# A change to a kernel

A Trainium2 kernel in raw Bass. Each change is traced through the code before it is run; then its result is given, and at the end why.

## The inputs

From the reference program:

~~~python
kernel_name = 'mk_conv_seq_d2_conv_nchw512_r2_df1198'
~~~

The reference program's inputs, by name, type and shape:

~~~text
x: float32 [4, 256, 32, 32]
L0_conv_wq: float32 [256, 256]
L0_conv_wk: float32 [256, 256]
L0_conv_wv: float32 [256, 256]
L0_conv_dw_kernel: float32 [768, 1, 5, 5]
L0_conv_pw_kernel: float32 [768, 8, 1, 1]
L0_conv_proj_kernel: float32 [256, 512, 1, 1]
L0_conv_bn_gamma: float32 [256]
L0_conv_bn_beta: float32 [256]
L0_conv_bn_mean: float32 [256]
L0_conv_bn_var: float32 [256]
L1_conv_f_w: float32 [256, 256]
L1_conv_f_b: float32 [256]
L1_conv_g_w: float32 [256, 256]
L1_conv_g_b: float32 [256]
L1_conv_h_w: float32 [256, 256]
L1_conv_h_b: float32 [256]
L1_conv_o_w: float32 [256, 256]
L1_conv_o_b: float32 [256]
~~~

## The kernel

This version passes the check below. Parts that the changes do not touch are left out, as marked.

~~~python
from contextlib import ExitStack
import numpy as np
import concourse.bass as bass
from concourse import mybir
ALU = mybir.AluOpType
ACT = mybir.ActivationFunctionType
AX = mybir.AxisListType
F32 = mybir.dt.float32
F32R = mybir.dt.float32r
P = 128
B = 4
C = 256
SIDE = 32
N = SIDE * SIDE
CK = C // P
HALF = N // 2
NB = N // P
D = 8
HEADS = C // D
HPT = P // D
TILES = 3 * CK
TAPS = 5
PAD = TAPS // 2
ROW = SIDE + PAD
IMG = (SIDE + 2 * PAD) * ROW + PAD
IMG += -IMG % 4
KV0 = PAD * ROW
RB = -(-SIDE * ROW // P)
SCW = P + 1
ROW_BUFS = 3
PT_BUFS = 2
ATT_EPS = 1e-15
BN_EPS = 1e-5
NORM_EPS = 1e-5
NTAPS = TAPS * TAPS
MIDDLE = NTAPS // 2
TAP_ORDER = [MIDDLE] + [i for i in range(NTAPS) if i not in (MIDDLE, MIDDLE + 1)] + [MIDDLE + 1]
DVE_TILES = (2, 3, 0, 1)
POOL_TILES = (4, 5)
SHARED_TILE = 1
LATE = 10
SHARED_TAPS = 7
PROD_BUFS = 3
KV_TILES = (2, 4, 5, 3)
Q_TILES = (0, 1)
PE_TILE, PE_SHARED_TILE = 5, 0
PE_SHARED_TAPS = 10
PE_TAPS = [(PE_TILE, i) for i in range(NTAPS)] + [(PE_SHARED_TILE, i) for i in range(PE_SHARED_TAPS)]
PE_SHARED_END = (PE_SHARED_TILE, PE_SHARED_TAPS)
SHARED_AT = 32
CARRY = 18
def pool_order(taps):
    own = [(t, i) for i in range(NTAPS) for t in POOL_TILES]
    for i in range(SHARED_TAPS):
        own.insert(SHARED_AT + 2 * i, (SHARED_TILE, LATE + i))
    return [tap for tap in own if tap in taps]
LATE_SEQ = [(SHARED_TILE, i) for i in range(LATE)]
ALL_TAPS = [(t, i) for t in range(TILES) for i in range(NTAPS)]
POOL_SEQ = pool_order(ALL_TAPS)
FIRST_POOL_SEQ = pool_order([tap for tap in ALL_TAPS if tap not in PE_TAPS])
DVE_SEQ = [(t, i) for t in DVE_TILES for i in range(NTAPS) if (t, i) not in POOL_SEQ + LATE_SEQ]
DVE_TAPS, PRODUCTS = len(DVE_SEQ), len(POOL_SEQ)
KV_TAPS = sum(t not in Q_TILES for t, _ in DVE_SEQ)
assert DVE_SEQ.index(PE_SHARED_END) < DVE_TAPS - CARRY
POOL_STARTS = [(t, 0) for t in POOL_TILES] + [(SHARED_TILE, LATE)]
ADD_SEQ = [tap for tap in POOL_SEQ if tap not in POOL_STARTS]
FIRST_ADD_SEQ = [tap for tap in FIRST_POOL_SEQ if tap not in POOL_STARTS]
POOL_ADDS = len(ADD_SEQ)
TAPS_SCORES_PW, TAPS_DEN_PW, TAPS_SCORES_RAW, TAPS_DEN_RAW = 10, 4, 1, 0
TAPS_Q_PW = (2, 3)
TAPS_PROJ = (0, 1, 0, 0, 0, 0, 1, 2)
TAPS_HT = (0, 2, 0, 2)
TAPS_FOLD = (1, 0)
TAPS_T = (0, 2, 0, 1)
TAPS_Q_RAW = (0, 1)
TAPS_MAX = (2, 2, 2, 2, 2, 2, 0, 1, 0, 0)
TAPS_ATT = (0, 0, 4, 4, 2, 2, 3, 5, 2, 1)
LATES_PWKV = (2, 1, 0, 1, 0, 1, 0, 0)
LATES_RAWKV = (3, 0, 0, 1, 6, 4, 5, 1)
PRODUCTS_RAWKV = (0, 0, 0, 1, 0, 1, 0, 0)
PRODUCTS_PWQ = 2
PRODUCTS_RAWQ = (0, 0, 1, 1)
PRODUCTS_KVT = (0, 0, 1, 0, 0, 1, 1, 1, 2)
PRODUCTS_MB = 3
PRODUCTS_X1 = (2, 1, 2, 0)
PRODUCTS_X1T = (0, 2, 1, 0)
PRODUCTS_FOLD = 1
PRODUCTS_T = (1, 2, 0, 3)
PRODUCTS_EXP = (2, 3, 4, 1, 1, 2, 1, 0, 0, 1)
PRODUCTS_ATT = (1, 2, 2, 1, 1, 4, 3, 5, 0, 3)
RSTD_AT = (15, 15)
FIRST_TAPS = 65
FIRST_WEIGHTS = 24
FIRST_PRODUCTS_RAWKV = (0, 0, 0, 1, 2, 0, 0, 2)
FIRST_PRODUCTS_KVT = (0, 1, 0, 0, 0, 0, 0, 0, 0)
FIRST_PRODUCTS_RAWQ = (0, 0, 0, 2)
FIRST_PRODUCTS_CONV = (10, 7, 6)
FIRST_PRODUCTS_M = 18
A_BANKS = 4
D_BANKS = 2
A_RAWKV, A_RAWQ, A_KVT, A_PWQ, A_PWKV, A_X1T = 2 * len(KV_TILES), 2 * len(Q_TILES), RB, 2 * CK, NB, NB // 2
A_CONV = 2
D_BC, D_PROJ, D_T, D_HT = 2 * CK, 2 * CK, 2 * CK, NB // 2
UNITS = [(0, 0), (1, 0), (0, 1), (1, 1)]
QUARTERS = 4
QUARTER = N // QUARTERS
KD_STEP = HEADS + HPT
E_PAIR, T_PAIR = 0, 2
STORES = 4
def conv_seq_kernel(nc, x, wqkv, dw, pw, proj, bn, fgw, hw, ow, l1b, masks, out):
    with ExitStack() as ctx:
        def sb(name, shape, dt=F32):
            return ctx.enter_context(nc.sbuf_tensor(name, shape, dt))
        def sem(name):
            return ctx.enter_context(nc.semaphore(name))
        x_in = sb("x_in", [P, CK, N])
        hi = sb("hi", [P, CK, N], F32R)
        lo = sb("lo", [P, CK, N], F32R)
        t_hi = sb("t_hi", [P, CK, N], F32R)
        t_lo = sb("t_lo", [P, CK, N], F32R)
        raw = sb("raw", [P, TILES, IMG])
        conv = sb("conv", [P, TILES, N])
        rows = sb("rows", [P, ROW_BUFS, N])
        q_raw = sb("q_raw", [P, 2, CK, N])
        prod = sb("prod", [P, PROD_BUFS, N])
        pt = sb("pt", [P, PT_BUFS, NB, P])
        kt = sb("kt", [P, RB, C])
        vt = sb("vt", [P, RB, CK, SCW + 1])
        x1 = sb("x1", [P, CK, N])
        x1_t = sb("x1_t", [P, NB, C])
        ht = sb("ht", [P, NB, C])
        wqkv_hi = sb("wqkv_hi", [P, CK, TILES * P], F32R)
        wqkv_lo = sb("wqkv_lo", [P, CK, TILES * P], F32R)
        fg = sb("fg", [P, CK, C])
        fold_hi = sb("fold_hi", [P, CK, C], F32R)
        fold_lo = sb("fold_lo", [P, CK, C], F32R)
        pw_sb = sb("pw_sb", [P, TILES, P])
        proj_sb = sb("proj_sb", [P, 2 * CK, C])
        dw_sb = sb("dw_sb", [P, TILES, NTAPS])
        oh_w = sb("oh_w", [P, CK, C])
        mask_sb = sb("mask_sb", [P, 2 * P + HPT + CK * P])
        bn_sb = sb("bn_sb", [P, 4, CK])
        l1b_sb = sb("l1b_sb", [P, 4, CK])
        small = sb("small", [P, 16, 8])
        oh_b = sb("oh_b", [P, C])
        s_masked = sb("s_masked", [P, CK, P])
        s_t = sb("s_t", [P, CK, P])
        kd = sb("kd", [P, CK * KD_STEP])
        mb = sb("mb", [P, 2 * CK, C])
        den = sb("den", [P, QUARTER])
        stats = sb("stats", [P, CK, 2, 6])
        mv = sb("mv", [P, CK, 2])
        row_c = sb("row_c", [P, NB])
        late = rows[:, CK, :]
        qp = rows[:, 0:CK, :]
        ident = mask_sb[:, 0:P]
        mask_blk = mask_sb[:, P:2 * P]
        mask_head = mask_sb[:, 2 * P:2 * P + HPT]
        head_rows = mask_sb[:, 2 * P + HPT:].rearrange("p (h m) -> p h m", h=CK)
        raw_img = raw[:, :, 0:(SIDE + 2 * PAD) * ROW].rearrange("p t (y x) -> p t y x", x=ROW)
        wqkv_st = conv[:, 0:2, :].rearrange("p a n -> p (a n)")[:, 0:CK * TILES * P].rearrange(
            "p (k m) -> p k m", k=CK)
        fg_st = conv[:, 2, :].rearrange("p (w k m) -> p w k m", w=2, k=CK)
        hw_st = conv[:, 3, 0:CK * C].rearrange("p (k m) -> p k m", k=CK)
        ow_st = conv[:, 3, CK * C:].rearrange("p (k m) -> p k m", k=CK)
        gamma, beta, mean, var = (bn_sb[:, i, :] for i in range(4))
        f_b, g_b, h_b, o_b = (l1b_sb[:, i, :] for i in range(4))
        bn_ve, bn_scale, bn_shift, minus_half = (small[:, i, 0:CK] for i in range(4))
        neg_max, row_sum, row_rcp = (small[:, i, :] for i in (5, 6, 7))
        u_b, row_v, row_c0 = small[:, 11, 0:CK], small[:, 11, CK:2 * CK], small[:, 11, 2 * CK:2 * CK + 1]
        rstd_mean, rstd_v, rstd_mean_v, t_b = (small[:, i, 0:CK] for i in range(12, 16))
        ones = small[:, 4, 0:1]
        stat_ve, stat_rstd = (small[:, i, 0:CK] for i in (8, 9))
        bn_tmp = small[:, 10, 0:CK]
        ps = ctx.enter_context(nc.psum_tensor("ps", [P, 8, 512], F32))
        acc = ps[:, 6:8, :].rearrange("p a n -> p (a n)").rearrange("p (y x) -> p y x", x=SIDE)
        qkv_loaded = sem("qkv_loaded")
        conv_loaded = sem("conv_loaded")
        w_loaded = sem("w_loaded")
        x_loaded = sem("x_loaded")
        res_loaded = sem("res_loaded")
        stored = sem("stored")
        weights_hi = sem("weights_hi")
        weights_lo = sem("weights_lo")
        constants_set = sem("constants_set")
        images_cleared = sem("images_cleared")
        bn_ve_ready = sem("bn_ve_ready")
        bn_rstd_ready = sem("bn_rstd_ready")
        bn_ready = sem("bn_ready")
        diagonals_ready = sem("diagonals_ready")
        oh_full = sem("oh_full")
        oh_w_ready = sem("oh_w_ready")
        fg_full = sem("fg_full")
        fg_ready = sem("fg_ready")
        vec_full = sem("vec_full")
        vec_ready = sem("vec_ready")
        hi_ready = sem("hi_ready")
        lo_ready = sem("lo_ready")
        a_full = sem("a_full")
        a_free = sem("a_free")
        d_full = sem("d_full")
        d_free = sem("d_free")
        den_ready = sem("den_ready")
        bc_part = sem("bc_part")
        conv_dve = sem("conv_dve")
        prod_ready = sem("prod_ready")
        conv_pool = sem("conv_pool")
        dve_step = sem("dve_step")
        res_biased = sem("res_biased")
        var_ready = sem("var_ready")
        rstd_ready = sem("rstd_ready")
        x1_ready = sem("x1_ready")
        x1_hi = sem("x1_hi")
        stat_products = sem("stat_products")
        fold_ready = sem("fold_ready")
        fold_hi_ready = sem("fold_hi_ready")
        t_hi_ready = sem("t_hi_ready")
        e_full = sem("e_full")
        row_max = sem("row_max")
        max_ready = sem("max_ready")
        exp_done = sem("exp_done")
        rcp_ready = sem("rcp_ready")
        t_full = sem("t_full")
        t_free = sem("t_free")
        CONV_LOADS, W_LOADS = 16 * 3, 16 * 6
        A_AT, D_AT = {}, {}
        def lay_out(table, units, b, at):
            for name, n in units:
                table[name, b] = at
                at += n
            return at
        a_end = lay_out(A_AT, [("raw_kv", A_RAWKV), ("kvt", A_KVT), ("raw_q", A_RAWQ), ("conv", A_CONV),
                               ("conv_shared", A_CONV), ("st_raw", 1), ("mb_raw", 1)], 0, 0)
        d_end = lay_out(D_AT, [("sc_raw", 1), ("den_raw", 1), ("bc_raw", D_BC)], 0, 0)
        A_FIRST, D_FIRST = a_end, d_end
        for b_ in range(B):
            nx = b_ + 1 < B
            a_end = lay_out(A_AT, [("pwkv", A_PWKV)], b_, a_end)
            a_end = lay_out(A_AT, [("raw_kv", A_RAWKV * nx)], b_ + 1, a_end)
            a_end = lay_out(A_AT, [("pwq", A_PWQ), ("st_pw", 1)], b_, a_end)
            a_end = lay_out(A_AT, [("raw_q", A_RAWQ * nx), ("kvt", A_KVT * nx)], b_ + 1, a_end)
            a_end = lay_out(A_AT, [("mb_pw", 1)], b_, a_end)
            a_end = lay_out(A_AT, [("st_raw", nx), ("mb_raw", nx)], b_ + 1, a_end)
            a_end = lay_out(A_AT, [("x1t", A_X1T)], b_, a_end)
            d_end = lay_out(D_AT, [("sc_pw", 1), ("den_pw", 1), ("bc_pw", D_BC)], b_, d_end)
            d_end = lay_out(D_AT, [("sc_raw", nx)], b_ + 1, d_end)
            d_end = lay_out(D_AT, [("proj", D_PROJ), ("ht", D_HT), ("fold", 1), ("row", 1), ("t", D_T)], b_, d_end)
            d_end = lay_out(D_AT, [("den_raw", nx), ("bc_raw", D_BC * nx)], b_ + 1, d_end)
            d_end = lay_out(D_AT, [("v", NB)], b_, d_end)
        def dve_count(b, n):
            return DVE_TAPS * b + n
        def product_count(b, n):
            return len(FIRST_POOL_SEQ) + (PRODUCTS + LATE) * b - PRODUCTS + n
        def add_count(b, n):
            return len(FIRST_ADD_SEQ) + (POOL_ADDS + LATE - 1) * b - POOL_ADDS + n
        def late_product_count(b, n):
            return product_count(b, PRODUCTS) + n
        def late_add_count(b, n):
            return add_count(b, POOL_ADDS) + n
        def a_bank(slot):
            return ps[:, slot % A_BANKS, :]
        def d_bank(slot):
            return ps[:, 4 + slot % D_BANKS, :]
        def split_lo(engine, b):
            for h in range(2):
                engine.wait_ge(hi_ready, 2 * b + h + 1)
                cols = slice(h * HALF, (h + 1) * HALF)
                engine.tensor_tensor(lo[:, :, cols], x_in[:, :, cols], hi[:, :, cols].bitcast(F32),
                                     ALU.subtract).then_inc(lo_ready, 1)
        def shift(i):
            return TAP_ORDER[i] // TAPS - PAD, TAP_ORDER[i] % TAPS - PAD
        def weight(t, i):
            return dw_sb[:, t, TAP_ORDER[i]:TAP_ORDER[i] + 1]
        def tap_view(t, i):
            dy, dx = shift(i)
            o = (PAD + dy) * ROW + PAD + dx
            return raw[:, t, o:o + SIDE * ROW].rearrange("p (y x) -> p y x", x=ROW)[:, :, 0:SIDE]
        def image_drained(b, t):
            return (A_AT["raw_q", b] + 2 * (Q_TILES.index(t) + 1) if t in Q_TILES
                    else A_AT["raw_kv", b] + 2 * (KV_TILES.index(t) + 1))
        def conv_read(b, t):
            return A_AT["pwq", b] + A_PWQ if t in Q_TILES else A_AT["pwkv", b] + A_PWKV
        def inner(image, i):
            dy, dx = shift(i)
            return image[:, max(0, -dy):SIDE - max(0, dy), max(0, -dx):SIDE - max(0, dx)]
        def square(image):
            return image.rearrange("p (y x) -> p y x", x=SIDE)
        def diagonal(t, i):
            n = PE_TAPS.index((t, i))
            for buffer in (conv[:, PE_SHARED_TILE, :], ht[:, 0:4, :].rearrange("p a c -> p (a c)"),
                           ht[:, 4:8, :].rearrange("p a c -> p (a c)"), x1[:, 0, :], x1[:, 1, :]):
                if n < N // P:
                    return buffer[:, n * P:(n + 1) * P]
                n -= N // P
        block = ctx.enter_context(nc.Block())
        @block.sync
        def _(sp):
            def load_x(b):
                sp.dma_start(x_in[:], x[b]).then_inc(x_loaded, 16)
            def load_residual(b):
                sp.dma_start(x1[:], x[b]).then_inc(res_loaded, 16)
            sp.dma_start(wqkv_st, wqkv).then_inc(qkv_loaded, 16)
            load_x(0)
            sp.dma_start(mask_sb[:], masks).then_inc(conv_loaded, 16)
            sp.dma_start(dw_sb[:], dw).then_inc(conv_loaded, 16)
            sp.dma_start(bn_sb[:], bn).then_inc(conv_loaded, 16)
            sp.dma_start(l1b_sb[:], l1b).then_inc(w_loaded, 16)
            sp.dma_start(fg_st, fgw).then_inc(w_loaded, 16)
            sp.dma_start(hw_st, hw).then_inc(w_loaded, 16)
            sp.dma_start(ow_st, ow).then_inc(w_loaded, 16)
            sp.dma_start(pw_sb[:], pw).then_inc(w_loaded, 16)
            sp.dma_start(proj_sb[:], proj).then_inc(w_loaded, 16)
            sp.wait_ge(lo_ready, 2)
            load_x(1)
            sp.wait_ge(a_free, A_FIRST)
            load_residual(0)
            for b in range(B):
                if b + 2 < B:
                    sp.wait_ge(lo_ready, 2 * (b + 2))
                    load_x(b + 2)
                if b + 1 < B:
                    sp.wait_ge(d_full, D_AT["row", b] + 1)
                    load_residual(b + 1)
                for q in range(STORES):
                    blocks = slice(q * NB // STORES, (q + 1) * NB // STORES)
                    sp.wait_ge(d_free, D_AT["v", b] + (q + 1) * NB // STORES)
                    sp.dma_start(out[b][:, blocks, :], x1_t[:, blocks, :]).then_inc(stored, 16)
            sp.wait_ge(stored, 16 * STORES * B)
        @block.tensor
        def _(pe):
            def a_slot(slot):
                if slot >= A_BANKS:
                    pe.wait_ge(a_free, slot - A_BANKS + 1)
                return a_bank(slot)
            def d_slot(slot):
                if slot >= D_BANKS:
                    pe.wait_ge(d_free, slot - D_BANKS + 1)
                return d_bank(slot)
            def split_product(dst, terms, before_lo=lambda: None):
                for k, (lh, ll, rh, rl) in enumerate(terms):
                    pe.matmul(dst, lh, rh, start=(k == 0), stop=False)
                    pe.matmul(dst, ll, rh, start=False, stop=False)
                before_lo()
                for k, (lh, ll, rh, rl) in enumerate(terms):
                    mm = pe.matmul(dst, lh, rl, start=False, stop=(k == len(terms) - 1))
                return mm
            def raw_qkv(b, slot, tiles):
                for u in range(2 * len(tiles)):
                    t, h = tiles[u // 2], u % 2
                    if u < 2:
                        pe.wait_ge(lo_ready, 2 * b + h + 1)
                    cols = slice(h * HALF, (h + 1) * HALF)
                    split_product(a_slot(slot + u), [
                        (wqkv_hi[:, k, t * P:(t + 1) * P], wqkv_lo[:, k, t * P:(t + 1) * P],
                         hi[:, k, cols], lo[:, k, cols]) for k in range(CK)]).then_inc(a_full, 1)
            def kv_transposes(b):
                pe.wait_ge(a_free, A_AT["raw_kv", b] + A_RAWKV)
                for j in range(A_KVT):
                    dst = a_slot(A_AT["kvt", b] + j)
                    for t in range(CK, TILES):
                        c0 = (t - CK) * P
                        mm = pe.transpose(dst[:, c0:c0 + P], raw[:, t, KV0 + j * P:KV0 + (j + 1) * P], ident)
                    mm.then_inc(a_full, 1)
            def diagonal_conv(slot, t, taps):
                for h in range(A_CONV):
                    bank = a_slot(slot + h)
                    for i in range(taps):
                        dst, view = square(bank), tap_view(t, i)
                        y0, y1 = h * SIDE // 2, (h + 1) * SIDE // 2
                        if i > 0:
                            dy, dx = shift(i)
                            y0, y1 = max(y0, -dy), min(y1, SIDE - dy)
                            x0, x_end = max(0, -dx), SIDE - max(0, dx)
                            dst = dst[:, y0 - h * SIDE // 2:y1 - h * SIDE // 2, x0:x_end]
                            view = view[:, y0:y1, x0:x_end]
                        else:
                            view = view[:, y0:y1, :]
                        mm = pe.matmul(dst, diagonal(t, i), view, start=(i == 0), stop=(i == taps - 1))
                    mm.then_inc(a_full, 1)
            def scores(slot, kv_done, blocks):
                pe.wait_ge(a_free, kv_done)
                dst = d_slot(slot)
                for h in range(CK):
                    for j in range(blocks):
                        mm = pe.matmul(dst[:, h * C:h * C + SCW], kt[:, j, h * P:(h + 1) * P],
                                       vt[:, j, h, 0:SCW], start=(j == 0), stop=(j == blocks - 1))
                mm.then_inc(d_full, 1)
            def score_transposes(slot, scores_slot):
                pe.wait_ge(d_free, scores_slot + 1)
                dst = a_slot(slot)
                for h in range(CK):
                    mm = pe.transpose(dst[:, h * P:(h + 1) * P], s_masked[:, h, :], ident)
                mm.then_inc(a_full, 1)
            def denominators(slot, scores_slot, q, q_done):
                pe.wait_ge(d_free, scores_slot + 1)
                pe.wait_ge(a_free, q_done)
                dst = d_slot(slot)
                for h in range(CK):
                    for g in range(QUARTERS):
                        mm = pe.matmul(dst[HEADS * g:HEADS * (g + 1), 0:QUARTER], kd[:, HEADS * h:HEADS * (h + 1)],
                                       q[:, h, g * QUARTER:(g + 1) * QUARTER], start=(h == 0), stop=(h == CK - 1))
                mm.then_inc(d_full, 1)
            def fused_weights(slot, st_slot, kind):
                pe.wait_ge(a_free, st_slot + 1)
                dst = a_slot(slot)
                for h in range(CK):
                    mm = pe.matmul(dst[:, h * C:(h + 1) * C], s_t[:, h, :], proj_sb[:, CK * kind + h, :],
                                   start=True, stop=True)
                mm.then_inc(a_full, 1)
            def spread_denominators(slot, dens, h):
                pe.wait_ge(den_ready, dens)
                banks = [d_slot(slot + 2 * h + i) for i in range(2)]
                for i in range(2):
# ... lines 414 to 420 left out
                    if i == 0:
                        mm.then_inc(bc_part, 1)
                mm.then_inc(d_full, 2)
            def energy(b, i):
                if i > 0:
                    pe.wait_ge(exp_done, NB * b + i)
                q = slice(i * P, (i + 1) * P)
                steps = [(t_hi[:, k, q], m[:, k]) for k in range(CK) for m in (hi, lo)]
                steps += [(t_lo[:, k, q], hi[:, k]) for k in range(CK)]
                for s, (lhs, m) in enumerate(steps):
                    for h in range(2):
                        mm = pe.matmul(ps[:, E_PAIR + h, :], lhs, m[:, h * HALF:(h + 1) * HALF],
                                       start=(s == 0), stop=(s == len(steps) - 1))
                mm.then_inc(e_full, 1)
            def p_transposes(b, i):
                pe.wait_ge(exp_done, NB * b + i + 1)
                for u in range(2):
                    if i > 0:
                        pe.wait_ge(t_free, 16 * b + 2 * (i - 1) + u + 1)
                    for j in range(4):
                        key = (4 * u + j) * P
                        mm = pe.transpose(ps[:, T_PAIR + u, j * P:(j + 1) * P], rows[:, i % ROW_BUFS, key:key + P],
                                          ident)
                    mm.then_inc(t_full, 1)
            def values(b, i):
                pe.wait_ge(t_free, 16 * b + 2 * (i + 1))
                dst = d_slot(D_AT["v", b] + i)
                for j in range(NB):
                    mm = pe.matmul(dst[:, 0:C], pt[:, i % PT_BUFS, j, :], ht[:, j, :],
                                   start=(j == 0), stop=(j == NB - 1))
                mm.then_inc(d_full, 1)
            def output_weights(b, u):
                pe.wait_ge(x1_hi, D_PROJ * b + (CK if u < D_HT // 2 else D_PROJ))
                dst = d_slot(D_AT["ht", b] + u)
                for i in range(2):
                    n = slice((2 * u + i) * P, (2 * u + i + 1) * P)
                    for k in range(CK):
                        mm = pe.matmul(dst[:, i * C:(i + 1) * C], x1[:, k, n], oh_w[:, k, :],
                                       start=(k == 0), stop=(k == CK - 1))
                mm.then_inc(d_full, 1)
            def body(b):
                with_next = b + 1 < B
# ... lines 463 to 474 left out
                for i in range(A_PWQ):
                    t, h = i // 2, i % 2
                    cols = slice(h * HALF, (h + 1) * HALF)
                    dst = a_slot(A_AT["pwq", b] + i)
                    if i == 0:
                        pe.wait_ge(conv_dve, dve_count(b, DVE_TAPS))
                    mm = pe.matmul(dst, pw_sb[:, t, :], conv[:, t, cols], start=True, stop=(t != SHARED_TILE))
                    if t == SHARED_TILE:
                        if h == 0:
                            pe.wait_ge(conv_pool, late_add_count(b, LATE - 1))
                        mm = pe.matmul(dst, pw_sb[:, t, :], late[:, cols], start=False, stop=True)
                    mm.then_inc(a_full, 1)
                score_transposes(A_AT["st_pw", b], D_AT["sc_pw", b])
# ... lines 488 to 499 left out
                for u, (c, h) in enumerate(UNITS):
                    dst = d_slot(D_AT["proj", b] + u)
                    for k in range(2 * CK):
                        q = q_raw[:, b % 2] if k < CK else qp
                        mm = pe.matmul(dst, mb[:, k, c * P:(c + 1) * P], q[:, k % CK, h * HALF:(h + 1) * HALF],
                                       start=(k == 0), stop=(k == 2 * CK - 1))
                    mm.then_inc(d_full, 1)
                if with_next:
                    score_transposes(A_AT["st_raw", b + 1], D_AT["sc_raw", b + 1])
# ... lines 509 to 513 left out
                output_weights(b, 3)
                pe.wait_ge(x1_hi, D_PROJ * (b + 1))
                for u in range(A_X1T):
                    dst = a_slot(A_AT["x1t", b] + u)
# ... lines 518 to 523 left out
                for c in range(CK):
                    pe.wait_ge(rstd_ready, CK * b + c + 1)
                    for k in range(CK):
                        mm = pe.matmul(dst[:, k * C + c * P:k * C + (c + 1) * P],
                                       stat_rstd[:, c:c + 1].to_broadcast([P, P]), ident, start=True, stop=True)
                mm.then_inc(d_full, 1)
                dst = d_slot(D_AT["row", b])
                pe.wait_ge(stat_products, b + 1)
# ... lines 532 to 538 left out
                for i in range(NB):
                    for k in range(CK):
                        mm = pe.matmul(dst[:, i:i + 1], x1[:, k, i * P:(i + 1) * P], rstd_v[:, k:k + 1],
                                       start=(k == 0), stop=(k == CK - 1))
                mm.then_inc(d_full, 1)
                pe.wait_ge(d_free, D_AT["fold", b] + 1)
                for u, (c, h) in enumerate(UNITS):
                    cols, m = slice(h * HALF, (h + 1) * HALF), slice(c * P, (c + 1) * P)
                    split_product(d_slot(D_AT["t", b] + u),
                                  [(fold_hi[:, k, m], fold_lo[:, k, m], hi[:, k, cols], lo[:, k, cols])
                                   for k in range(CK)]).then_inc(d_full, 1)
                if with_next:
                    denominators(D_AT["den_raw", b + 1], D_AT["sc_raw", b + 1], q_raw[:, (b + 1) % 2],
                                 A_AT["raw_q", b + 1] + A_RAWQ)
                pe.wait_ge(a_free, A_AT["x1t", b] + A_X1T)
# ... lines 554 to 561 left out
                for i in range(2, NB):
                    if i == NB // 2:
                        pe.wait_ge(d_free, D_AT["t", b] + D_T)
                    energy(b, i)
                    p_transposes(b, i - 1)
                    values(b, i - 2)
                p_transposes(b, NB - 1)
                values(b, NB - 2)
                values(b, NB - 1)
                pe.wait_ge(t_free, 16 * (b + 1))
            pe.wait_ge(weights_lo, 1)
            raw_qkv(0, A_AT["raw_kv", 0], KV_TILES)
            pe.wait_ge(w_loaded, W_LOADS)
            for m in range(CK):
                for k in range(CK):
                    mm = pe.matmul(ps[:, 4, m * C:(m + 1) * C], hw_st[:, k, m * P:(m + 1) * P], ow_st[:, k, :],
                                   start=(k == 0), stop=(k == CK - 1))
            mm.then_inc(oh_full, 1)
            for m in range(CK):
                for k in range(CK):
                    mm = pe.matmul(ps[:, 5, m * C:(m + 1) * C], fg_st[:, 0, k, m * P:(m + 1) * P], fg_st[:, 1, k, :],
                                   start=(k == 0), stop=(k == CK - 1))
            mm.then_inc(fg_full, 1)
            pe.wait_ge(oh_w_ready, 1)
            for m in range(CK):
                cols = slice(m * P, (m + 1) * P)
                for k in range(CK):
                    pe.matmul(ps[:, 4, cols], h_b[:, k:k + 1].to_broadcast([P, P]), ow_st[:, k, cols],
                              start=(k == 0), stop=False)
                pe.matmul(ps[:, 4, cols], o_b[:, m:m + 1].to_broadcast([P, P]), ident, start=False, stop=True)
            vec = ps[:, 4, C:C + 5]
            for m in range(CK):
                cols = slice(m * P, (m + 1) * P)
                for k in range(CK):
                    mm = pe.matmul(vec[:, m:m + 1], fg_st[:, 1, k, cols], f_b[:, k:k + 1],
                                   start=(k == 0), stop=(k == CK - 1))
                for k in range(CK):
                    mm = pe.matmul(vec[:, CK + m:CK + m + 1], fg_st[:, 0, k, cols], g_b[:, k:k + 1],
                                   start=(k == 0), stop=(k == CK - 1))
            for k in range(CK):
                mm = pe.matmul(vec[:, 2 * CK:2 * CK + 1], f_b[:, k:k + 1].to_broadcast([P, P]), g_b[:, k:k + 1],
                               start=(k == 0), stop=(k == CK - 1))
            mm.then_inc(vec_full, 1)
            kv_transposes(0)
            raw_qkv(0, A_AT["raw_q", 0], Q_TILES)
            pe.wait_ge(a_free, A_AT["raw_q", 0] + A_RAWQ)
            pe.wait_ge(diagonals_ready, 1)
            diagonal_conv(A_AT["conv", 0], PE_TILE, NTAPS)
            diagonal_conv(A_AT["conv_shared", 0], PE_SHARED_TILE, PE_SHARED_TAPS)
            pe.wait_ge(vec_ready, 1)
            scores(D_AT["sc_raw", 0], A_AT["kvt", 0] + A_KVT, RB)
            score_transposes(A_AT["st_raw", 0], D_AT["sc_raw", 0])
            denominators(D_AT["den_raw", 0], D_AT["sc_raw", 0], q_raw[:, 0], A_AT["raw_q", 0] + A_RAWQ)
            fused_weights(A_AT["mb_raw", 0], A_AT["st_raw", 0], 0)
            for h in range(CK):
                spread_denominators(D_AT["bc_raw", 0], 1, h)
            for b in range(B):
                body(b)
        @block.scalar
        def _(act):
            def split_x(b):
                act.wait_ge(x_loaded, 16 * (b + 1))
                for h in range(2):
                    cols = slice(h * HALF, (h + 1) * HALF)
                    act.activation(hi[:, :, cols], x_in[:, :, cols], ACT.Copy).then_inc(hi_ready, 1)
            def raw_qkv(b, slot, tiles, products):
                for u in range(2 * len(tiles)):
                    t, h = tiles[u // 2], u % 2
                    act.wait_ge(a_full, slot + u + 1)
                    src = a_bank(slot + u)
                    if t < CK:
                        act.activation(q_raw[:, b % 2, t, h * HALF:(h + 1) * HALF], src, ACT.Relu)
                    y0 = PAD + h * SIDE // 2
                    act.copy(raw_img[:, t, y0:y0 + SIDE // 2, PAD:PAD + SIDE],
                             src.rearrange("p (y x) -> p y x", x=SIDE)).then_inc(a_free, 1)
                    products(u)
            def conv_products(b, first, last):
                seq, adds = (POOL_SEQ, ADD_SEQ) if b else (FIRST_POOL_SEQ, FIRST_ADD_SEQ)
                for n in range(first, min(last, len(seq))):
                    t, i = seq[n]
                    if (t, i) in POOL_STARTS:
                        act.wait_ge(a_free, image_drained(b, t))
                        if b:
                            act.wait_ge(a_full, conv_read(b - 1, t))
                        dst, part = conv[:, t, :], False
                    else:
                        m = adds.index((t, i))
                        if b:
                            act.wait_ge(conv_pool, add_count(b, max(m - PROD_BUFS + 1, 0)))
                        elif m >= PROD_BUFS:
                            act.wait_ge(conv_pool, m - PROD_BUFS + 1)
                        dst, part = prod[:, m % PROD_BUFS, :], True
                    product(dst, t, i, part)
            def product(dst, t, i, part):
                dst, view = square(dst), tap_view(t, i)
                if part:
                    dst, view = inner(dst, i), inner(view, i)
                act.activation(dst, view, ACT.Copy, scale=weight(t, i)).then_inc(prod_ready, 1)
            def late_products(b, first, last):
                for n in range(first, min(last, LATE)):
                    if n > 0:
                        act.wait_ge(conv_pool, late_add_count(b, max(n - PROD_BUFS, 0)))
                    product(late if n == 0 else prod[:, (n - 1) % PROD_BUFS, :], *LATE_SEQ[n], n > 0)
            def keys_values(slot, units, products):
                for j in range(units):
                    act.wait_ge(a_full, slot + j + 1)
                    src = a_bank(slot + j)
                    act.activation(kt[:, j, :], src[:, 0:C], ACT.Relu)
                    act.copy(vt[:, j, :, 0:P], src[:, C:2 * C].rearrange("p (h d) -> p h d", h=CK)).then_inc(a_free, 1)
                    products(j)
            def score_transposes(slot):
                act.wait_ge(a_full, slot + 1)
                act.copy(s_t[:], a_bank(slot)[:, 0:C].rearrange("p (h m) -> p h m", h=CK)).then_inc(a_free, 1)
            def fused_weights(slot, kind):
                act.wait_ge(a_full, slot + 1)
                act.copy(mb[:, CK * kind:CK * (kind + 1), :],
                         a_bank(slot).rearrange("p (h m) -> p h m", h=CK)).then_inc(a_free, 1)
            def diagonal_conv(slot, t):
                for h in range(A_CONV):
                    act.wait_ge(a_full, slot + h + 1)
                    act.copy(conv[:, t, h * HALF:(h + 1) * HALF], a_bank(slot + h)).then_inc(a_free, 1)
            def body(b):
                with_next = b + 1 < B
                done, late_done = [0], [0]
                def lates(n):
                    late_products(b, late_done[0], late_done[0] + n)
                    late_done[0] += n
                def products(n):
                    if with_next and n:
                        lates(LATE)
                        conv_products(b + 1, done[0], done[0] + n)
                        done[0] += n
                def spread(counts):
                    return lambda u: products(counts[u])
# ... lines 696 to 709 left out
                if with_next:
                    act.wait_ge(conv_dve, dve_count(b, DVE_TAPS))
                    act.wait_ge(conv_pool, late_add_count(b, LATE - 1))
                    raw_qkv(b + 1, A_AT["raw_q", b + 1], Q_TILES, spread(PRODUCTS_RAWQ))
                    act.wait_ge(d_full, D_AT["sc_pw", b] + 1)
                    keys_values(A_AT["kvt", b + 1], A_KVT, spread(PRODUCTS_KVT))
                act.wait_ge(res_loaded, 16 * (b + 1))
# ... lines 717 to 721 left out
                for u, (c, h) in enumerate(UNITS):
                    cols = slice(h * HALF, (h + 1) * HALF)
                    act.wait_ge(x1_ready, D_PROJ * b + u + 1)
                    act.copy(x1[:, c, cols], d_bank(D_AT["proj", b] + u))
                    act.activation(hi[:, c, cols], d_bank(D_AT["proj", b] + u), ACT.Copy).then_inc(x1_hi, 1)
                    products(PRODUCTS_X1[u])
                if with_next:
# ... lines 729 to 739 left out
                act.activation(fold_hi[:], d_bank(D_AT["fold", b]).rearrange("p (k m) -> p k m", k=CK),
                               ACT.Copy).then_inc(fold_hi_ready, 1)
                products(PRODUCTS_FOLD)
                act.wait_ge(d_free, D_AT["row", b] + 1)
                for u, (c, h) in enumerate(UNITS):
                    act.wait_ge(d_full, D_AT["t", b] + u + 1)
                    act.activation(t_hi[:, c, h * HALF:(h + 1) * HALF], d_bank(D_AT["t", b] + u),
                                   ACT.Identity, bias=t_b[:, c:c + 1]).then_inc(t_hi_ready, 1)
                    products(PRODUCTS_T[u])
                def exps(i):
                    act.wait_ge(max_ready, NB * b + i + 1)
                    if i >= ROW_BUFS:
                        act.wait_ge(t_full, 16 * b + 2 * (i - ROW_BUFS) + 2)
                    act.activation(rows[:, i % ROW_BUFS, :],
                                   ps[:, E_PAIR:E_PAIR + 2, :].rearrange("p a n -> p (a n)"), ACT.Exp,
                                   bias=neg_max[:, i:i + 1], accum_out=row_sum[:, i:i + 1]).then_inc(exp_done, 1)
                def transposed(i):
                    if i >= PT_BUFS:
                        act.wait_ge(d_full, D_AT["v", b] + i - PT_BUFS + 1)
                    for u in range(2):
                        act.wait_ge(t_full, 16 * b + 2 * i + u + 1)
                        act.copy(pt[:, i % PT_BUFS, 4 * u:4 * u + 4, :],
                                 ps[:, T_PAIR + u, :].rearrange("p (j q) -> p j q", j=4)).then_inc(t_free, 1)
# ... lines 763 to 772 left out
            act.wait_ge(qkv_loaded, 16)
            act.activation(wqkv_hi[:], wqkv_st, ACT.Copy).then_inc(weights_hi, 1)
            split_x(0)
            done = [0]
            def products(n):
                conv_products(0, done[0], done[0] + n)
                done[0] += n
# ... lines 780 to 802 left out
        def _(dve):
            steps = [0]
            def step(op):
                op.then_inc(dve_step, 1)
                steps[0] += 1
                dve.wait_ge(dve_step, steps[0])
            def tap(dst, t, i, before=acc):
                w = weight(t, i)
                if before is None:
                    return dve.tensor_scalar(dst, tap_view(t, i), w, None, ALU.mult)
                view = tap_view(t, i)
                if dst is before:
                    view, dst, before = (inner(a, i) for a in (view, dst, before))
                return dve.scalar_tensor_tensor(dst, view, w, before, ALU.mult, ALU.add)
# ... lines 817 to 842 left out
            def scores(slot):
                dve.wait_ge(d_full, slot + 1)
                src = d_bank(slot).rearrange("p (h c) -> p h c", h=CK)
                dve.tensor_tensor(s_masked[:], src[:, :, 0:P], mask_blk.unsqueeze(1).to_broadcast([P, CK, P]), ALU.mult)
                heads = kd.rearrange("p (h g) -> p h g", g=KD_STEP)[:, :, 0:HPT]
                dve.tensor_tensor(heads, mask_head.unsqueeze(1).to_broadcast([P, CK, HPT]),
                                  src[:, :, P:P + 1].to_broadcast([P, CK, HPT]), ALU.mult).then_inc(d_free, 1)
            def denominators(slot):
                dve.wait_ge(d_full, slot + 1)
                dve.tensor_scalar(den[:], d_bank(slot)[:, 0:QUARTER], ATT_EPS, None, ALU.add).then_inc(d_free, 1)
                dve.wait_ge(d_free, slot + 1)
                dve.reciprocal(den[:], den[:]).then_inc(den_ready, 1)
            def scaled_queries(slot, q, t):
                for h in range(2):
                    u = 2 * t + h
                    cols = slice(h * HALF, (h + 1) * HALF)
                    dve.wait_ge(d_full, slot + u + 1)
                    dve.tensor_tensor(q[:, t, cols], q[:, t, cols], d_bank(slot + u), ALU.mult).then_inc(d_free, 1)
            def body(b):
                with_next = b + 1 < B
                done = [0]
                def taps(n):
                    if with_next:
                        last = min(done[0] + n, DVE_TAPS - CARRY)
                        conv_taps(b + 1, done[0], last)
                        done[0] = last
# ... lines 869 to 880 left out
                for u, (c, h) in enumerate(UNITS):
                    cols = slice(h * HALF, (h + 1) * HALF)
                    bank = d_bank(D_AT["proj", b] + u)
                    dve.wait_ge(d_full, D_AT["proj", b] + u + 1)
                    dve.scalar_tensor_tensor(bank, bank, bn_scale[:, c:c + 1], x1[:, c, cols],
                                             ALU.mult, ALU.add).then_inc(x1_ready, 1)
                    taps(TAPS_PROJ[2 * u])
                    dve.wait_ge(x1_hi, D_PROJ * b + u + 1)
                    op = dve.bn_stats(stats[:, c, h, :], x1[:, c, cols])
                    if h == 1:
                        step(op)
                        step(dve.bn_aggr(mv[:, c, :], stats[:, c, :, :]))
                        dve.tensor_scalar(stat_ve[:, c:c + 1], mv[:, c, 1:2], NORM_EPS, None,
                                          ALU.add).then_inc(var_ready, 1)
                    dve.tensor_tensor(lo[:, c, cols], bank, hi[:, c, cols].bitcast(F32),
                                      ALU.subtract).then_inc(d_free, 1)
                    taps(TAPS_PROJ[2 * u + 1])
                for u in range(D_HT):
                    s = D_AT["ht", b] + u
                    if u == D_HT // 2:
# ... lines 901 to 903 left out
                        dve.tensor_tensor(rstd_mean_v, rstd_mean, row_v, ALU.mult).then_inc(stat_products, 1)
                    dve.wait_ge(d_full, s + 1)
                    dve.tensor_tensor(ht[:, 2 * u:2 * u + 2, :], d_bank(s).rearrange("p (i c) -> p i c", i=2),
                                      oh_b[:].unsqueeze(1).to_broadcast([P, 2, C]), ALU.add).then_inc(d_free, 1)
                    taps(TAPS_HT[u])
                s = D_AT["fold", b]
                folded = d_bank(s).rearrange("p (k m) -> p k m", k=CK)
                dve.wait_ge(d_full, s + 1)
                for k in range(CK):
                    op = dve.scalar_tensor_tensor(folded[:, k, :], fg[:, k, :], stat_rstd[:, k:k + 1], folded[:, k, :],
# ... lines 914 to 918 left out
                s = D_AT["row", b]
                dve.wait_ge(d_full, s + 1)
                bank = d_bank(s)
                step(dve.tensor_tensor(t_b, u_b, bank[:, NB:NB + CK], ALU.subtract))
# ... lines 923 to 926 left out
                for u, (c, h) in enumerate(UNITS):
                    cols = slice(h * HALF, (h + 1) * HALF)
                    dve.wait_ge(t_hi_ready, D_T * b + u + 1)
                    dve.scalar_tensor_tensor(t_lo[:, c, cols], d_bank(D_AT["t", b] + u),
                                             t_b[:, c:c + 1], t_hi[:, c, cols].bitcast(F32),
                                             ALU.add, ALU.subtract).then_inc(d_free, 1)
                    taps(TAPS_T[u])
# ... lines 934 to 936 left out
                for i in range(NB + 2):
# ... lines 938 to 944 left out
                    if i < CK and with_next:
                        scaled_queries(D_AT["bc_raw", b + 1], q_raw[:, (b + 1) % 2], i)
                        taps(TAPS_Q_RAW[i])
                    taps(TAPS_MAX[i])
# ... lines 949 to 951 left out
                    if i >= 2:
                        s = D_AT["v", b] + i - 2
                        dve.wait_ge(d_full, s + 1)
                        dve.wait_ge(rcp_ready, NB * b + i - 1)
                        dve.scalar_tensor_tensor(x1_t[:, i - 2, :], d_bank(s)[:, 0:C], row_rcp[:, i - 2:i - 1],
# ... lines 957 to 985 left out
            for t in range(CK):
                scaled_queries(D_AT["bc_raw", 0], q_raw[:, 0], t)
            conv_taps(0, FIRST_TAPS, DVE_TAPS - CARRY)
            for b in range(B):
                body(b)
        @block.gpsimd
        def _(pool):
            def rstd(b, c):
                pool.wait_ge(var_ready, CK * b + c + 1)
                pool.tensor_tensor(stat_rstd[:, c:c + 1], stat_ve[:, c:c + 1], minus_half[:, c:c + 1],
                                   ALU.pow).then_inc(rstd_ready, 1)
            def add(total, m, i):
                total, product = inner(square(total), i), inner(square(prod[:, m % PROD_BUFS, :]), i)
                pool.tensor_tensor(total, total, product, ALU.add).then_inc(conv_pool, 1)
            def conv_adds(b, first, last):
                seq, adds = (POOL_SEQ, ADD_SEQ) if b else (FIRST_POOL_SEQ, FIRST_ADD_SEQ)
                for m in range(first, min(last, len(adds))):
                    t, i = adds[m]
                    n = seq.index((t, i)) + 1
                    pool.wait_ge(prod_ready, product_count(b, n) if b else n)
                    if (t, i - 1) in adds:
                        before = adds.index((t, i - 1)) + 1
                        pool.wait_ge(conv_pool, add_count(b, before) if b else before)
                    add(conv[:, t, :], m, i)
            def late_adds(b):
                for m in range(LATE - 1):
                    pool.wait_ge(prod_ready, late_product_count(b, m + 2))
                    if m > 0:
                        pool.wait_ge(conv_pool, late_add_count(b, m))
                    add(late, m, LATE_SEQ[m + 1][1])
            pool.memset(raw[:], 0.0).then_inc(images_cleared, 1)
            pool.wait_ge(constants_set, 1)
            pool.wait_ge(bn_ve_ready, 1)
            pool.tensor_tensor(bn_tmp, bn_ve, minus_half, ALU.pow).then_inc(bn_rstd_ready, 1)
            conv_adds(0, 0, 4)
            split_lo(pool, 1)
            conv_adds(0, 4, POOL_ADDS)
            for b in range(B):
                late_adds(b)
                if b + 1 < B:
                    conv_adds(b + 1, 0, RSTD_AT[0])
                rstd(b, 0)
                if b + 1 < B:
                    conv_adds(b + 1, RSTD_AT[0], RSTD_AT[1])
                rstd(b, 1)
                if b + 1 < B:
                    conv_adds(b + 1, RSTD_AT[1], POOL_ADDS)
                if b + 2 < B:
                    split_lo(pool, b + 2)
def _partitioned(a, rows):
    return np.ascontiguousarray(np.moveaxis(a.reshape(rows, P, *a.shape[1:]), 0, 1))
def kernel(x, L0_conv_wq, L0_conv_wk, L0_conv_wv, L0_conv_dw_kernel, L0_conv_pw_kernel, L0_conv_proj_kernel,
# ... lines 1038 to 1051 left out
    head_rows = np.tile(np.kron(np.eye(HEADS), np.ones((1, D))), (QUARTERS, 1))
# ... lines 1053 to 1070 left out
    ins = [nc.dram_tensor(n, v.shape, mybir.dt.from_np(v.dtype), kind="ExternalInput").ap() for n, v in arrays.items()]
    out = nc.dram_tensor("out_dram", (B, P, NB, C), F32, kind="ExternalOutput").ap()
# ... lines 1073 to 1078 left out
~~~

## The check

Each version is built for the chip and then run in the instruction-level simulator with its race detector on. The run must end, and the outputs must be finite and agree with the reference within bounds. A version can fail by a data race, a semaphore race, a deadlock, NaN or inf, wrong values, a read of memory that it has not written, or a refusal by the build. The simulator fills memory that was never written with NaN and refuses most reads of bytes that still belong to an earlier tile. The race detector takes semaphore waits and drains, with what follows from them, as order. Queue order serves between TensorE's matmuls and transposes, except in the row-tile case below; on another engine it does not order a compute instruction's write after an earlier compute instruction's read, whatever the distance. It also counts as data races, when nothing orders them, two engines on one PSUM bank and 32-partition quadrant, reads included; two matmuls from different row tiles of one tiling mode into one bank and quadrant; and two Pool instructions in which different Q7 cores both read or both write the same 16 partitions, the cores being counted from each operand's start partition. A wait on an engine's compute instruction covers its earlier compute instructions. Most reads of SBUF or PSUM bytes last written under another tensor's name are refused, padding included.

## Change 1, to the kernel above

~~~diff
--- before.py
+++ after.py
@@ -40,7 +40,7 @@
 SHARED_TILE = 1
 LATE = 10
 SHARED_TAPS = 7
-PROD_BUFS = 3
+PROD_BUFS = 5
 KV_TILES = (2, 4, 5, 3)
 Q_TILES = (0, 1)
 PE_TILE, PE_SHARED_TILE = 5, 0
@@ -113,7 +113,6 @@
             return ctx.enter_context(nc.sbuf_tensor(name, shape, dt))
         def sem(name):
             return ctx.enter_context(nc.semaphore(name))
-        x_in = sb("x_in", [P, CK, N])
         hi = sb("hi", [P, CK, N], F32R)
         lo = sb("lo", [P, CK, N], F32R)
         t_hi = sb("t_hi", [P, CK, N], F32R)
@@ -265,7 +264,7 @@
             for h in range(2):
                 engine.wait_ge(hi_ready, 2 * b + h + 1)
                 cols = slice(h * HALF, (h + 1) * HALF)
-                engine.tensor_tensor(lo[:, :, cols], x_in[:, :, cols], hi[:, :, cols].bitcast(F32),
+                engine.tensor_tensor(lo[:, :, cols], q_raw[:, b % 2, :, cols], hi[:, :, cols].bitcast(F32),
                                      ALU.subtract).then_inc(lo_ready, 1)
         def shift(i):
             return TAP_ORDER[i] // TAPS - PAD, TAP_ORDER[i] % TAPS - PAD
@@ -296,7 +295,7 @@
         @block.sync
         def _(sp):
             def load_x(b):
-                sp.dma_start(x_in[:], x[b]).then_inc(x_loaded, 16)
+                sp.dma_start(q_raw[:, b % 2], x[b]).then_inc(x_loaded, 16)
             def load_residual(b):
                 sp.dma_start(x1[:], x[b]).then_inc(res_loaded, 16)
             sp.dma_start(wqkv_st, wqkv).then_inc(qkv_loaded, 16)
@@ -310,13 +309,12 @@
             sp.dma_start(ow_st, ow).then_inc(w_loaded, 16)
             sp.dma_start(pw_sb[:], pw).then_inc(w_loaded, 16)
             sp.dma_start(proj_sb[:], proj).then_inc(w_loaded, 16)
-            sp.wait_ge(lo_ready, 2)
             load_x(1)
             sp.wait_ge(a_free, A_FIRST)
             load_residual(0)
             for b in range(B):
                 if b + 2 < B:
-                    sp.wait_ge(lo_ready, 2 * (b + 2))
+                    sp.wait_ge(d_full, D_AT["proj", b] + D_PROJ)
                     load_x(b + 2)
                 if b + 1 < B:
                     sp.wait_ge(d_full, D_AT["row", b] + 1)
@@ -623,7 +621,7 @@
                 act.wait_ge(x_loaded, 16 * (b + 1))
                 for h in range(2):
                     cols = slice(h * HALF, (h + 1) * HALF)
-                    act.activation(hi[:, :, cols], x_in[:, :, cols], ACT.Copy).then_inc(hi_ready, 1)
+                    act.activation(hi[:, :, cols], q_raw[:, b % 2, :, cols], ACT.Copy).then_inc(hi_ready, 1)
             def raw_qkv(b, slot, tiles, products):
                 for u in range(2 * len(tiles)):
                     t, h = tiles[u // 2], u % 2
~~~

### Trace

1. Hunks in order.
 - `PROD_BUFS` 3 to 5: `prod` slots, and the `conv_pool` thresholds in `conv_products` and `late_products`.
 - `x_in` removed.
 - `split_lo` reads `q_raw[:, b % 2, :, cols]`.
 - `load_x` writes `q_raw[:, b % 2]`, still on `x_loaded`.
 - `sp.wait_ge(lo_ready, 2)` before `load_x(1)` removed.
 - The wait before `load_x(b + 2)` becomes `d_full >= D_AT["proj", b] + D_PROJ`.
 - `split_x` reads `q_raw`.

2. Space. `x_in` was CK*N*4 = 8192 bytes per partition, and two more `prod` slots are 2*1024*4 = 8192. The total is unchanged.

3. Does the ring of five let a product overwrite one not yet added? In `conv_products(0)`, m = 0..4 need no wait; m = 5 takes slot 0 and waits for `conv_pool >= 1`, the add of m = 0. For b > 0, m = 20 waits for `add_count(b, 16)`, which includes the add of m = 15, the previous user of slot 0. m = 0..4 wait for `add_count(b, 0)`, all earlier adds including the previous late ones. In `late_products`, n = 6 uses slot 0 and waits for `late_add_count(b, 1)`, the add of late product 1 from slot 0; n = 9 waits for 4, covering n = 4 from slot 3. n = 1..5 wait for all of that image's conv adds. The reuse is covered, and these waits only get looser, so they make no new cycle.

4. Operands. `q_raw[:, b % 2, :, cols]` has shape [128, 2, 512], like the old slice, fp32 in SBUF, and starts at partition 0. ScalarE and Pool may both read it. The name is the one the DMA writes, so no foreign tensor is read.

5. Can the Relu write of `q_raw[:, b % 2]` overtake the reads of x? `split_lo` increments `lo_ready` after its reads; PE's `raw_qkv` waits `2 * b + h + 1` for its first two units, then computes and increments `a_full`; ScalarE waits for that before the Relu. The subtraction itself waited on `hi_ready`, so the `split_x` read is in the chain too.

6. Reuse by `load_x(b + 2)`. For b = 0 it overwrites half 0. That half's last printed readers are the projection matmuls `q = q_raw[:, b % 2] if k < CK else qp`. PE issues them after the denominators, and the new wait asks for all four proj units. Matmuls complete in program order, by the Trainium skill's TensorE page, so the earlier matmul reads are covered. The DVE's `scaled_queries` writes go through `d_free`; the wait from which proj takes the last of them lies partly in left-out lines 488 to 499. For b = 1 the half is 1, likewise. No printed line contradicts the order.

7. What did the removed `lo_ready` wait provide besides protecting `x_in`? `lo_ready >= 2` followed `hi_ready`, which followed `act.wait_ge(x_loaded, 16 * (b + 1))` with b = 0. So `load_x(1)` could not be issued until the wait for 16 had been met by `load_x(0)` alone. Now SP issues `load_x(0)`, nine weight DMAs with no wait among them, and then `load_x(1)`. Both x loads carry `.then_inc(x_loaded, 16)`.

8. Is anything else ordering them? Between the two loads stand only `dma_start` lines. The Trainium skill's DMA page says that DMAs from one issuing queue do not complete in FIFO order, that engines finish independently, and that two DMAs in flight on one semaphore can satisfy a wait before the first has landed. So `x_loaded >= 16` for image 0 can be met by increments of `load_x(1)` together with, or instead of, those of `load_x(0)`. ScalarE's `split_x(0)` would then read unlanded bytes of `q_raw[:, 0]`. The different destination halves prevent a write overlap but not this ambiguity. Nothing printed closes it.

9. Other semaphores. `load_x(2)` follows proj(0), after image 1 was projected into kv in body(0) in the usual flow, though the exact `split_x(1)` line is left out. The weight semaphores are waited on in full (`W_LOADS` = 96 for six DMAs), and `qkv_loaded` has one DMA.

10. Weighing. The ring sizes and the reuse of `q_raw` hold as printed. The certain fault is the pair of unordered x loads on one semaphore with an intermediate wait at 16: it is present on every schedule as a wait different increments can meet. A data race on `q_raw[:, 0]` is its consequence. The forecast is a semaphore race on `x_loaded`.

Verdict before the run: it fails with a semaphore race (chance of passing: 6 in 100).

### Result

The version failed with a semaphore race.

~~~text
SemaphoreRace: Activation (I-2998) waits for semaphore $103 x_loaded >= 16, which can be met by SP (I-53) (incremented it to 16) and also by SP (I-63) (incremented it to 32): on hardware the wait may pass after either.
~~~

## Trying a fix

Steps 7 and 8 found this: I-53 is `load_x(0)`, I-63 is `load_x(1)`, and Activation's I-2998 is the `x_loaded >= 16` wait of `split_x(0)`. A repair can order `load_x(1)` after the first load's increments; SP waiting for 16 there does so without restoring `x_in`.

~~~diff
--- before.py
+++ after.py
@@ -310,4 +310,5 @@
             sp.dma_start(pw_sb[:], pw).then_inc(w_loaded, 16)
             sp.dma_start(proj_sb[:], proj).then_inc(w_loaded, 16)
+            sp.wait_ge(x_loaded, 16)
             load_x(1)
             sp.wait_ge(a_free, A_FIRST)
~~~

Only `load_x(0)` can have met SP's new wait, so increments of `load_x(1)` come after those that `split_x(0)` counts, even if ScalarE has not waited yet. The wait needs nothing beyond an already issued DMA, so it adds no cycle. `load_x(2)` and `load_x(3)` follow projections that likely depend on the preceding image's split. The remaining risk is a hidden race on `q_raw` or `prod` through left-out lines, though the printed chains cover their reuse. Chance of passing: 85 in 100.

The patched version passed the check.

The run confirms that waiting for 16 on `x_loaded` before `load_x(1)` cures the fault; the patched version was not run on a chip. It gives up only the overlap of `load_x(1)` with `load_x(0)`. A semaphore for each half of `q_raw`, in `load_x` and `split_x`, would be another place to mend. The forecast's link from later loads to the preceding split rests partly on left-out lines. No hunk was tested alone.

## Why change 1 failed

The rule is in the Trainium skill's DMA page: two DMAs in flight on one semaphore can meet a wait before the first has fully landed. In the passing kernel `sp.wait_ge(lo_ready, 2)` closed this, because `lo_ready` followed `hi_ready`, which ScalarE raises only after its wait for 16. A chip can be harmed: ScalarE may split an image 0 that is partly unlanded (not run).

The trace in hindsight. The cause was reached by steps 7 and 8, and the message confirms it. The counts that hold on recounting are 8192 bytes each way in step 2, nine DMAs in step 7, 96 from six DMAs in step 9, and the ring thresholds in step 3. Step 6 left the last `scaled_queries` ordering to left-out lines, and step 9 the place of `split_x(1)`. The patched version keeps the larger ring and the `q_raw` reuse and passes, so the checker finds no fault in either.

To carry over. When a wait before a DMA is deleted because its buffer is gone, check whether that wait also kept two DMAs on one semaphore from being in flight together. If it did, a wait for the first one's count can be ambiguous; a semaphore for each in-flight buffer, or issuing the second DMA only after a wait for the first one's full count, cures it.
